# A change to a kernel

A Trainium2 kernel in raw Bass. Each change is traced through the code before it is run; then its result is given, and at the end why.

## The inputs

The reference program's inputs, by name, type and shape:

~~~text
x: float32 [4, 128, 128, 128]
L0_conv_A_kernel: float32 [128, 7, 7]
L0_conv_B_kernel: float32 [128, 7, 7]
L0_conv_gate_A_kernel: float32 [128, 7, 7]
L0_conv_gate_B_kernel: float32 [128, 7, 7]
L0_conv_W_out: float32 [128, 128]
L0_conv_b_out: float32 [128]
L1_conv_wf0: float32 [128, 128]
L1_conv_uf0: float32 [128, 128]
L1_conv_bf0: float32 [128]
L1_conv_wf1: float32 [128, 128]
L1_conv_uf1: float32 [128, 128]
L1_conv_bf1: float32 [128]
L1_conv_wi: float32 [128, 128]
L1_conv_ui: float32 [128, 128]
L1_conv_bi: float32 [128]
L1_conv_wo: float32 [128, 128]
L1_conv_uo: float32 [128, 128]
L1_conv_bo: float32 [128]
L1_conv_wc: float32 [128, 128]
L1_conv_uc: float32 [128, 128]
L1_conv_bc: float32 [128]
~~~

## The kernel

This version passes the check below. Parts that the changes do not touch are left out, as marked.

~~~python
from contextlib import ExitStack
import numpy as np
import concourse.bass as bass
from concourse import mybir
F32 = mybir.dt.float32
F16 = mybir.dt.float16
BF16 = mybir.dt.bfloat16
I32 = mybir.dt.int32
ALU = mybir.AluOpType
ACT = mybir.ActivationFunctionType
P = 128
B, HW, C = 4, 128, 128
T = 8
NT = HW // T
TILES = NT * NT
PH = T * T
K = 7
HALO = K // 2
UP, TP = NT + 2, NT + 1
PLANE = UP * TP
XP = NT * TP + NT
XROW = XP + 1
GC = 4
G = C // GC
GN_EPS = 1e-5
SCAN_EPS = 1e-6
STEPS = 8
PLAIN = 1.0 - 0.5 ** STEPS
SROWS = HW + T - 1
DIAGS = 2 * HW - 1
GATES = ("f0", "f1", "i", "o", "c")
NSIG = 4
NG = len(GATES)
W_EXP = 13
EXPONENT = 0x7F800000
TINY = 2.0 ** -100
CORNER = 2 * K - 1
SLOTS = 4
CONV_RING = 3
STAT_AHEAD = 2
TAP_GROUPS = (3, 5, 7, 9, 11, 13, 15)
W_MAX_GROUP = 17
def hold(engine, sem, value, held):
    engine.wait_ge(sem, value)
    engine.sem_inc(held, 1)
def kept_buffers(nc, ctx):
    def sb(name, shape, dtype=F32):
        return ctx.enter_context(nc.sbuf_tensor(name, shape, dtype))
    return {
        "kernels": sb("kernels", [P, 2, K * K]),
        "tap_sum": sb("tap_sum", [P, 1]),
        "corner_conv": sb("corner_conv", [P, K, K * B]),
        "bias": sb("gate_bias", [P, NG]),
        "ps_scale": sb("ps_scale", [P, 1]),
        "w_split": sb("gate_w_split", [P, 2, 2, NG, P], F16),
        "w_bias": sb("gate_w_bias", [P, NSIG * P], BF16),
    }
def stage1(nc, keep, x_tiles, toeplitz, corner_x, corner_kernels, lstm_w, lstm_b, lstm_b_row, conv_out, stats_out):
    with ExitStack() as ctx:
        def sb(name, shape):
            return ctx.enter_context(nc.sbuf_tensor(name, shape, F32))
        def sem(name):
            return ctx.enter_context(nc.semaphore(name))
        x_in = [sb(f"x_in{s}", [P, GC, B, PLANE]) for s in range(SLOTS)]
        toep = [sb(f"toep{s}", [P, GC, 2, P]) for s in range(SLOTS)]
        gate = [sb(f"gate{s}", [P, B * TILES]) for s in range(2)]
        prod = [sb(f"prod{s}", [P, 2, B * TILES]) for s in range(2)]
        soft = [sb(f"soft{s}", [P, 2 * B * TILES]) for s in range(2)]
        all_ones = sb("all_ones", [P, P])
        bn = sb("bn", [P, B, 6])
        mv = sb("mv", [P, B, 2])
        dev = sb("dev", [P, B])
        ssq = sb("ssq", [P, B])
# ... lines 74 to 83 left out
        bias_bf = ctx.enter_context(nc.sbuf_tensor("gate_bias_bf", [P, 3, NSIG * P], BF16))
        conv_ps = [ctx.enter_context(nc.psum_tensor(f"conv_ps{r}", [P, B * TILES], F32)) for r in range(CONV_RING)]
        mean_ps = ctx.enter_context(nc.psum_tensor("mean_ps", [P, 512], F32))
        ssq_ps = ctx.enter_context(nc.psum_tensor("ssq_ps", [P, 512], F32))
        x_loaded = [sem(f"x_loaded{s}") for s in range(SLOTS)]
# ... lines 89 to 109 left out
        soft_done = sem("soft_done")
        corner_loaded = sem("corner_loaded")
        w_loaded = sem("w_loaded")
        prepared = sem("prepared")
        w_part_max = sem("w_part_max")
        w_all_max = sem("w_all_max")
        block = ctx.enter_context(nc.Block())
        @block.sync
        def _(sp):
            def load(g):
                s = g % SLOTS
                used = GC * B * PLANE
                for half in range(2):
                    skip = half * (TP + 1)
                    src = x_tiles[g].rearrange("p c t -> p (c t)")[:, skip:used]
                    sp.dma_start(x_in[s][half * PH:(half + 1) * PH].rearrange("p c b t -> p (c b t)")[:, 0:used - skip],
                                 src).then_inc(x_loaded[s], 16)
                sp.dma_start(toep[s][:].rearrange("k c r m -> k (c r m)"), toeplitz[g]).then_inc(toep_loaded[s], 16)
            def store(g):
                s = g % SLOTS
                sp.wait_ge(rstd_ready, g + 1)
                sp.dma_start(stats_out[g:g + 1], shift_scale[s][0:1].rearrange("p k b -> p k b")
                             ).then_inc(stats_stored[s], 16)
                sp.wait_ge(soft_done, g + 1)
                sp.dma_start(conv_out[g * 2:g * 2 + 2].rearrange("q p t -> p q t"),
                             soft[g % 2][:].rearrange("p (q t) -> p q t", q=2)).then_inc(conv_stored[g % 2], 16)
            for g in range(2):
                load(g)
            sp.dma_start(corner[:], corner_x).then_inc(corner_loaded, 16)
            sp.dma_start(keep["kernels"][:], corner_kernels).then_inc(corner_loaded, 16)
            for g in range(2, SLOTS):
                load(g)
            sp.dma_start(w[:], lstm_w).then_inc(w_loaded, 16)
            sp.dma_start(keep["bias"][:], lstm_b).then_inc(w_loaded, 16)
            sp.dma_start(bias_row[:], lstm_b_row.partition_broadcast(P)).then_inc(w_loaded, 16)
            for g in range(G):
                if g + SLOTS < G:
                    sp.wait_ge(conv_done, GC * (g + 1))
                    load(g + SLOTS)
                if g >= 1:
                    store(g - 1)
            store(G - 1)
            for s in range(SLOTS):
                sp.wait_ge(stats_stored[s], 16 * (G // SLOTS))
            for s in range(2):
                sp.wait_ge(conv_stored[s], 16 * (G // 2))
        @block.gpsimd
        def _(pool):
            pool.memset(minus_half[:], -0.5).then_inc(half_set, 1)
            pool.wait_ge(half_set, 1)
            for g in range(G):
                s = g % SLOTS
                pool.wait_ge(var_ready, g + 1)
                if g >= SLOTS:
                    pool.wait_ge(stats_stored[s], 16 * (g // SLOTS))
                pool.tensor_tensor(shift_scale[s][:, 1, :], var_eps[g % 2][:], minus_half[:], ALU.pow
                                   ).then_inc(rstd_ready, 1)
                hold(pool, rstd_ready, g + 1, held)
                for b in range(B):
                    xs = x_in[s][:, :, b, 0:XP]
                    op = pool.tensor_scalar(xs, xs, shift_scale[s][:, 0, b:b + 1], shift_scale[s][:, 1, b:b + 1],
                                            ALU.add, ALU.mult)
                op.then_inc(normed, 1)
                if g == W_MAX_GROUP:
                    hold(pool, w_part_max, 1, held)
                    pool.partition_all_reduce(w_max[:, 1:2], w_max[:, 0:1], P, bass.bass_isa.ReduceOp.max
                                              ).then_inc(w_all_max, 1)
        @block.tensor
        def _(pe):
            def sum_of_means(g):
                pe.wait_ge(part_mean, g + 1)
                pe.matmul(mean_ps[:, 0:B], all_ones[:], mv[:, :, 0], start=True, stop=True).then_inc(sum_mean, 1)
            def sum_of_squares(g):
                pe.wait_ge(part_ssq, g + 1)
                pe.matmul(ssq_ps[:, 0:B], all_ones[:], ssq[:], start=True, stop=True).then_inc(sum_ssq, 1)
            def channel(g, c):
                m = g * GC + c
                if m >= CONV_RING:
                    pe.wait_ge(prod_done, m - CONV_RING + 1)
                for bb in range(0, B, 2):
                    for right in range(2):
                        rhs = tiles_of(x_in[g % SLOTS], c, bb, right)
                        mm = pe.matmul(conv_ps[m % CONV_RING][:, bb * TILES:(bb + 2) * TILES],
                                       toep[g % SLOTS][:, c, right, :], rhs, start=(right == 0), stop=(right == 1))
                mm.then_inc(conv_done, 1)
            pe.wait_ge(ones_set, 1)
            for g in range(STAT_AHEAD):
                sum_of_means(g)
                sum_of_squares(g)
            for g in range(G):
                pe.wait_ge(normed, g + 1)
                pe.wait_ge(toep_loaded[g % SLOTS], 16 * (g // SLOTS + 1))
                channel(g, 0)
                channel(g, 1)
                channel(g, 2)
                if g + STAT_AHEAD < G:
                    sum_of_means(g + STAT_AHEAD)
                channel(g, 3)
                if g + STAT_AHEAD < G:
                    sum_of_squares(g + STAT_AHEAD)
        @block.scalar
        def _(act):
            def sigmoid(g, c):
                m = g * GC + c
                main = slice(c % 2 * PH, c % 2 * PH + PH)
                other = slice(PH - c % 2 * PH, P - c % 2 * PH)
                act.wait_ge(conv_done, m + 1)
                act.activation(gate[c // 2][main], conv_ps[m % CONV_RING][other], ACT.Sigmoid).then_inc(gate_done, 1)
            def exp_log(g):
                act.preload_act_table_set("natural_log_exp_and_others")
                act.wait_ge(abs_done, g + 1)
                act.activation(soft[g % 2][:], soft[g % 2][:], ACT.Exp, scale=-1.0).then_inc(exp_done, 1)
                act.wait_ge(exp_done, g + 1)
                act.activation(soft[g % 2][:], soft[g % 2][:], ACT.Ln, bias=1.0).then_inc(log_done, 1)
            act.preload_act_table_set("sigmoid_and_others")
            for g in range(G):
                sigmoid(g, 0)
                sigmoid(g, 1)
                if g:
                    exp_log(g - 1)
                    act.preload_act_table_set("sigmoid_and_others")
                sigmoid(g, 2)
                sigmoid(g, 3)
            exp_log(G - 1)
        @block.vector
        def _(dve):
            def part_means(g):
                s = g % SLOTS
                dve.wait_ge(x_loaded[s], 32 * (g // SLOTS + 1))
                for b in range(B):
                    half = x_in[s][:, :, b, 0:NT * TP].rearrange("p c (u t) -> p c u t", t=TP)
                    op = dve.bn_stats(bn[:, b, :], half[:, :, 0:NT:2, 0:NT])
                op.then_inc(bn_done, 1)
                dve.wait_ge(bn_done, g + 1)
                for b in range(B):
                    op = dve.bn_aggr(mv[:, b, :], bn[:, b, :])
                op.then_inc(part_mean, 1)
            def part_squares(g):
                s = g % SLOTS
                dve.wait_ge(sum_mean, g + 1)
                if g >= SLOTS:
                    dve.wait_ge(normed, g - SLOTS + 1)
                    dve.wait_ge(stats_stored[s], 16 * (g // SLOTS))
                dve.tensor_scalar(shift_scale[s][:, 0, :], mean_ps[:, 0:B], -1.0 / P, None, ALU.mult
                                  ).then_inc(dev_step, 1)
                dve.wait_ge(dev_step, 3 * g + 1)
                dve.tensor_tensor(dev[:], mv[:, :, 0], shift_scale[s][:, 0, :], ALU.add).then_inc(dev_step, 1)
                dve.wait_ge(dev_step, 3 * g + 2)
                dve.tensor_tensor(dev[:], dev[:], dev[:], ALU.mult).then_inc(dev_step, 1)
                dve.wait_ge(dev_step, 3 * g + 3)
                dve.tensor_tensor(ssq[:], dev[:], mv[:, :, 1], ALU.add).then_inc(part_ssq, 1)
            def variance(g):
                dve.wait_ge(sum_ssq, g + 1)
                if g >= 2:
                    dve.wait_ge(rstd_ready, g - 1)
                dve.tensor_scalar(var_eps[g % 2][:], ssq_ps[:, 0:B], 1.0 / P, GN_EPS, ALU.mult, ALU.add
                                  ).then_inc(var_ready, 1)
            def multiply(g, c):
                m = g * GC + c
                main = slice(c % 2 * PH, c % 2 * PH + PH)
                dve.wait_ge(gate_done, m + 1)
                dve.tensor_tensor(prod[g % 2][main, c // 2], conv_ps[m % CONV_RING][main], gate[c // 2][main], ALU.mult
                                  ).then_inc(prod_done, 1)
            def flat(g):
                return prod[g % 2][:].rearrange("p q t -> p (q t)")
            def absolute(g):
                dve.wait_ge(prod_done, GC * (g + 1))
                if g >= 2:
                    dve.wait_ge(conv_stored[g % 2], 16 * (g // 2))
                dve.tensor_scalar(soft[g % 2][:].bitcast(I32), flat(g).bitcast(I32), 0x7FFFFFFF, None,
                                  ALU.bitwise_and).then_inc(abs_done, 1)
            def softplus(g):
                dve.wait_ge(log_done, g + 1)
                dve.scalar_tensor_tensor(out=soft[g % 2][:], in0=flat(g), scalar=0.0, in1=soft[g % 2][:],
                                         op0=ALU.max, op1=ALU.add).then_inc(soft_done, 1)
            chained = [0]
            def chain(op):
                chained[0] += 1
                op.then_inc(prepared, 1)
                dve.wait_ge(prepared, chained[0])
# ... lines 290 to 302 left out
            def largest_weights():
                dve.wait_ge(w_loaded, 48)
                chain(dve.tensor_scalar(w_abs[:].bitcast(I32), w[:].bitcast(I32), 0x7FFFFFFF, None, ALU.bitwise_and))
                dve.tensor_reduce(w_max[:, 0:1], w_abs[:], mybir.AxisListType.X, ALU.max).then_inc(w_part_max, 1)
                dve.memset(keep["w_bias"][:], 0.0)
            def weight_scale():
                dve.wait_ge(w_all_max, 1)
                chain(dve.tensor_scalar(w_max[:, 2:3], w_max[:, 1:2], TINY, None, ALU.max))
                chain(dve.tensor_scalar(w_max[:, 3:4].bitcast(I32), w_max[:, 2:3].bitcast(I32), EXPONENT, None,
                                        ALU.bitwise_and))
                chain(dve.reciprocal(w_max[:, 2:3], w_max[:, 3:4]))
                chain(dve.tensor_scalar(w_scale[:], w_max[:, 2:3], 2.0 ** W_EXP, None, ALU.mult))
                chain(dve.tensor_scalar(keep["ps_scale"][:], w_max[:, 3:4], 2.0 ** -W_EXP, None, ALU.mult))
            def split_weights():
                chain(dve.tensor_scalar(w[:], w[:], w_scale[:, 0:1], None, ALU.mult))
                hi, lo = (keep["w_split"][:, q].rearrange("p a g m -> p (a g m)") for q in range(2))
                chain(dve.tensor_copy(hi, w[:]))
                chain(dve.tensor_tensor(lo, w[:], hi, ALU.subtract))
            def split_bias():
                chain(dve.tensor_scalar(bias_row[:], bias_row[:], w_scale[:, 0:1], None, ALU.mult))
                chain(dve.tensor_copy(bias_bf[:, 0], bias_row[:]))
                chain(dve.tensor_tensor(bias_rest[:, 0], bias_row[:], bias_bf[:, 0], ALU.subtract))
                chain(dve.tensor_copy(bias_bf[:, 1], bias_rest[:, 0]))
                chain(dve.tensor_tensor(bias_rest[:, 1], bias_rest[:, 0], bias_bf[:, 1], ALU.subtract))
                chain(dve.tensor_copy(bias_bf[:, 2], bias_rest[:, 1]))
                for q in range(3):
                    row = slice(32 * q, 32 * q + 1)
                    op = dve.tensor_copy(keep["w_bias"][row, :], bias_bf[row, q])
                chain(op)
            def extra(g):
                if g in TAP_GROUPS:
                    corner_taps(TAP_GROUPS.index(g))
                elif g == W_MAX_GROUP:
                    largest_weights()
                elif g == W_MAX_GROUP + 4:
                    weight_scale()
                elif g == W_MAX_GROUP + 5:
                    split_weights()
                elif g == W_MAX_GROUP + 6:
                    split_bias()
            dve.memset(all_ones[:], 1.0).then_inc(ones_set, 1)
            for g in range(STAT_AHEAD):
                part_means(g)
                part_squares(g)
                variance(g)
            for g in range(G):
                multiply(g, 0)
                if g + STAT_AHEAD < G:
                    part_means(g + STAT_AHEAD)
                multiply(g, 1)
                extra(g)
                if g:
                    softplus(g - 1)
                multiply(g, 2)
                if g + STAT_AHEAD < G:
                    part_squares(g + STAT_AHEAD)
                multiply(g, 3)
                absolute(g)
                if g + STAT_AHEAD < G:
                    variance(g + STAT_AHEAD)
            softplus(G - 1)
def tiles_of(x, c, b, right):
    rows = x[:, c, b:b + 2, right * TP:(right + NT) * TP].rearrange("p b (u t) -> p b u t", t=TP)
    return rows[:, :, :, 0:NT]
CHUNK = T // 2
CHUNKS = 2 * T
RING = 4
BANKS = 4
UNITS = CHUNKS * CHUNK // 2
S_LEN = (T - 1) * 2 * HW + T - 1 + HW * HW
def corner_phases(chunk):
    i, half = divmod(chunk, 2)
    if i <= HALO:
        th, row = 0, i + HALO
    elif i >= T - HALO:
        th, row = NT - 1, i - (T - HALO)
    else:
        return None
    if half == 0:
        return th, row, 0, HALO, HALO + 1, 0
    return th, row, 1, 0, HALO, NT - 1
def stage2(nc, keep, ln, conv, stats, x_res, w_out, b_out, group_mean, out, x2_last):
    with ExitStack() as ctx:
        def sb(name, shape):
            return ctx.enter_context(nc.sbuf_tensor(name, shape, F32))
        def sem(name):
            return ctx.enter_context(nc.semaphore(name))
        h_in = [sb(f"h_in{s}", [P, CHUNK, TILES]) for s in range(RING)]
        x_in = [sb(f"xr_in{s}", [P, CHUNK * TILES]) for s in range(RING)]
# ... lines 392 to 396 left out
        bias = sb("bias2", [P, 1])
# ... lines 398 to 409 left out
        ps = [ctx.enter_context(nc.psum_tensor(f"y_ps{s}", [P, 2 * TILES], F32)) for s in range(BANKS)]
        small_ps = ctx.enter_context(nc.psum_tensor("small_ps", [P, 512], F32))
# ... lines 412 to 414 left out
        x_loaded = [sem(f"xr_loaded{s}") for s in range(RING)]
# ... lines 416 to 432 left out
        ln_ready = sem("ln_ready")
        acc = keep["corner_conv"]
        block = ctx.enter_context(nc.Block())
        GRANT = 2 * RING
        IMAGES = 2
        TURNS = B // IMAGES
        def patches_before(chunk):
            return sum(corner_phases(c) is not None for c in range(chunk))
        PATCHES = patches_before(CHUNKS)
        @block.sync
        def _(sp):
            for q in range(2):
                sp.dma_start(gn[:, q, :], stats[:, q, :].unsqueeze(1).broadcast_to([G, GC, B])
                             ).then_inc(gn_loaded, 16)
            sp.dma_start(w_raw[:], w_out).then_inc(small_loaded, 16)
            sp.dma_start(avg[:], group_mean).then_inc(small_loaded, 16)
            sp.dma_start(b_col[:], b_out).then_inc(small_loaded, 16)
            with sp.Fori(0, TURNS) as turn:
                for image in range(IMAGES):
                    b = turn * IMAGES + image
                    for chunk in range(CHUNKS):
                        s = chunk % RING
                        sp.wait_ge(y_used, (b * CHUNKS + chunk) * 2 + (GRANT - 2 * RING + 2))
                        sp.dma_start(h_in[s][:], conv[:, chunk * CHUNK:(chunk + 1) * CHUNK, bass.ds(b, 1), :]
                                     .rearrange("c j b t -> c (j b) t")).then_inc(h_loaded[s], 16)
                        sp.dma_start(x_in[s][:], x_res[bass.ds(b, 1), :, chunk * CHUNK * TILES:(chunk + 1) * CHUNK * TILES]
                                     .rearrange("b c t -> (b c) t")).then_inc(x_loaded[s], 16)
        @block.tensor
        def _(pe):
            pe.wait_ge(weights_ready, 1)
            pe.matmul(small_ps[:, 0:1], w_plain[:], eps_col[:], start=True, stop=True).then_inc(bias_ps, 1)
            with pe.Fori(0, TURNS) as turn:
                for image in range(IMAGES):
                    for chunk in range(CHUNKS):
                        n = (turn * IMAGES + image) * CHUNKS + chunk
                        if corner_phases(chunk) is None:
                            pe.wait_ge(h_loaded[chunk % RING],
                                       ((turn * IMAGES + image) * (CHUNKS // RING) + chunk // RING + 1) * 16)
                        else:
                            pe.wait_ge(patched, (turn * IMAGES + image) * PATCHES + patches_before(chunk) + 1)
                        for half in range(2):
                            bank = (2 * chunk + half) % BANKS
                            pe.wait_ge(y_used, 2 * n + (half + 1 + GRANT - BANKS))
                            pe.matmul(ps[bank][:], w_plain[:], h_in[chunk % RING][:, 2 * half:2 * half + 2, :],
                                      start=True, stop=True).then_inc(y_done, 1)
            pe.wait_ge(stat_step, 1)
            pe.matmul(small_ps[:, 4:4 + B], avg[:], mv[:, :, 0], start=True, stop=True).then_inc(stat_ps, 1)
            pe.wait_ge(stat_step, 5)
            pe.matmul(small_ps[:, 8:8 + B], avg[:], dev[:], start=True, stop=True).then_inc(stat_ps, 1)
        @block.gpsimd
        def _(pool):
            pool.memset(minus_half[:], -0.5)
            pool.wait_ge(factor_ready, 1)
            with pool.Fori(0, TURNS) as turn:
                for image in range(IMAGES):
                    b = turn * IMAGES + image
                    for chunk in range(CHUNKS):
                        s = chunk % RING
                        phases = corner_phases(chunk)
                        if phases is None:
                            continue
                        hold(pool, h_loaded[s], (b * (CHUNKS // RING) + chunk // RING + 1) * 16, held)
                        th, row, j0, col, count, tw = phases
                        k = 2 * (b * PATCHES + patches_before(chunk))
                        cell = h_in[s][:, j0:j0 + count, (th + tw) % NT * NT + th]
                        fac = factor[:, row, col:col + count, bass.ds(b, 1)].rearrange("p k b -> p (k b)")
                        pool.tensor_scalar(cell, cell, SCAN_EPS, None, ALU.add).then_inc(patch, 1)
                        pool.wait_ge(patch, k + 1)
                        pool.tensor_tensor(cell, cell, fac, ALU.mult).then_inc(patch, 1)
                        hold(pool, patch, k + 2, held)
                        pool.tensor_scalar(cell, cell, SCAN_EPS, None, ALU.subtract).then_inc(patched, 1)
            pool.wait_ge(var_ready, 1)
            pool.tensor_tensor(ln[:, 1, :], var_eps[:], minus_half[:], ALU.pow).then_inc(ln_ready, 1)
            pool.wait_ge(ln_ready, 1)
        @block.scalar
        def _(act):
            act.wait_ge(corner_gate, 1)
            act.activation(zed[:], acc[:].rearrange("p i j -> p (i j)"), ACT.Sigmoid).then_inc(corner_sig, 1)
            act.wait_ge(corner_a, 1)
            a = acc[:].rearrange("p i j -> p (i j)")
            act.activation(zed[:], a, ACT.Sigmoid)
            act.activation(cc[:], a, ACT.Sigmoid, scale=-1.0).then_inc(corner_sig, 1)
            for b in range(B):
                image = b % IMAGES
                act.wait_ge(y_used, GRANT + (b + 1) * UNITS)
                rows = skewed[image][:, 0:(HW + T - 1) * HW].rearrange("p (r t i) -> p r t i", t=NT, i=T)
                for k in range(T - 1):
                    op = act.copy(rows[:, k, :, k + 1:T], rows[:, HW + k, :, k + 1:T])
                op.then_inc(folded, 1)
                act.wait_ge(folded, b + 1)
                if b == B - 1:
                    break
                for q in range(4):
                    r0, r1 = q * HW // 4, (q + 1) * HW // 4
                    act.dma_start(out[:, b, r0:r1, :].rearrange("c r i -> c (r i)"),
                                  skewed[image][:, r0 * HW:r1 * HW]).then_inc(stored[image], 16)
            for image, images in enumerate((2, 1)):
                act.wait_ge(stored[image], 16 * 4 * (images + 1))
        @block.vector
        def _(dve):
            steps = [0]
            def chain(op):
                steps[0] += 1
                op.then_inc(prep, 1)
                dve.wait_ge(prep, steps[0])
            dve.sem_inc(y_used, GRANT)
            for image in range(IMAGES):
                dve.sem_inc(stored[image], 16 * 4)
            dve.memset(eps_col[:], SCAN_EPS)
            dve.wait_ge(small_loaded, 48)
            dve.tensor_scalar(w_plain[:], w_raw[:], PLAIN, None, ALU.mult).then_inc(weights_ready, 1)
            dve.wait_ge(gn_loaded, 32)
            chain(dve.tensor_scalar(shift[:], gn[:, 0, :], keep["tap_sum"][:, 0:1], None, ALU.mult))
# ... lines 546 to 552 left out
            flat = acc[:].rearrange("p i (j b) -> p (i j) b", b=B)
            dve.tensor_tensor(flat, zed[:].rearrange("p (k b) -> p k b", b=B), kern, ALU.mult).then_inc(corner_a, 1)
            dve.wait_ge(corner_sig, 2)
            fac = factor[:].rearrange("p i j b -> p (i j b)")
# ... lines 557 to 565 left out
            def target(image, chunk, half, j):
                i, jj = chunk // 2, chunk % 2 * CHUNK + 2 * half + j
                start = (i + jj) * HW + i
                return skewed[image][:, start:start + HW * HW].rearrange("p (u r t i) -> p u r t i", r=T, t=NT, i=T)
            def bank_stats(b, image, chunk, half):
                src = target(image, chunk, half, 0)[:, :, 0:2, :, 0]
                unit = 2 * chunk + half
                out = bn[:, bass.ds(b, 1), unit, :].rearrange("p b s -> p (b s)")
                dve.bn_stats(out, src)
            with dve.Fori(0, TURNS) as turn:
                for image in range(IMAGES):
                    b = turn * IMAGES + image
                    dve.wait_ge(stored[image], turn * 64 + 64)
                    for chunk in range(CHUNKS):
                        s = chunk % RING
                        dve.wait_ge(x_loaded[s], (b * (CHUNKS // RING) + chunk // RING + 1) * 16)
                        for half in range(2):
                            unit = 2 * chunk + half
# ... lines 584 to 599 left out
            dve.engine_nop().then_inc(prep, 1)
            dve.wait_ge(prep, steps[0] + 1)
            for b in range(B):
                op = dve.bn_aggr(mv[:, b, :], bn[:, b].rearrange("p n s -> p (n s)"))
            op.then_inc(stat_step, 1)
            dve.wait_ge(stat_ps, 1)
            dve.tensor_scalar(ln[:, 0, :], small_ps[:, 4:4 + B], -1.0, None, ALU.mult).then_inc(stat_step, 1)
            dve.wait_ge(stat_step, 2)
            dve.tensor_tensor(dev[:], mv[:, :, 0], ln[:, 0, :], ALU.add).then_inc(stat_step, 1)
            dve.wait_ge(stat_step, 3)
            dve.tensor_tensor(dev[:], dev[:], dev[:], ALU.mult).then_inc(stat_step, 1)
            dve.wait_ge(stat_step, 4)
            dve.tensor_tensor(dev[:], dev[:], mv[:, :, 1], ALU.add).then_inc(stat_step, 1)
            dve.wait_ge(stat_ps, 2)
            dve.tensor_scalar(var_eps[:], small_ps[:, 8:8 + B], GN_EPS, None, ALU.add).then_inc(var_ready, 1)
ROWS = 8
X2_SLOTS = 3
H_SLOTS = 2
NORM_ROW = 3
SPLIT_SLOTS = 4
AHEAD = 3
MERGED = 10
DIRECT = 72
GRID = 1.5 * 2.0 ** 13
BIAS_ROWS = 65
def diagonal(d):
    return max(0, d - (HW - 1)), HW - abs(HW - 1 - d)
def lstm_steps():
    steps, before, last = [], [], {}
    for d in range(DIAGS):
        n = diagonal(d)[1]
        for b0, b1 in [(0, B)] if n <= MERGED else [(0, B // 2), (B // 2, B)]:
            before.append(max(last[b] for b in range(b0, b1)) if d else None)
            steps.append((d, b0, b1))
            for b in range(b0, b1):
                last[b] = len(steps) - 1
    return steps, before
def stage3(nc, prepared, ln, x2_last, out):
    steps, before = lstm_steps()
    last_step_of = {d: k for k, (d, _, _) in enumerate(steps)}
    blocks = [(d0, min(ROWS, DIAGS - d0)) for d0 in range(0, DIAGS, ROWS)]
    with ExitStack() as ctx:
        def sb(name, shape, dtype=F32):
            return ctx.enter_context(nc.sbuf_tensor(name, shape, dtype))
        def sem(name):
            return ctx.enter_context(nc.semaphore(name))
        w_split, w_bias, bias, ps_scale = prepared["w_split"], prepared["w_bias"], prepared["bias"], prepared["ps_scale"]
        ones = sb("ones", [P, 2 * HW], BF16)
        xhat = [sb(f"xhat{s}", [P, ROWS, B, HW]) for s in range(X2_SLOTS)]
# ... lines 649 to 659 left out
        ps = [ctx.enter_context(nc.psum_tensor(f"gates_ps{s}", [P, NG + 1, 2 * HW], F32)) for s in range(2)]
        states_clear = sem("states_clear")
        x2_loaded = [sem(f"x2_loaded{s}") for s in range(X2_SLOTS)]
# ... lines 663 to 665 left out
        xhat_ready = sem("xhat_ready")
# ... lines 667 to 673 left out
        A_STEP, A_SIG, A_CAND, A_TANH = 3, 1, 2, 3
        C_STEP, C_KEPT, C_PAIR, C_CELL = 4, 1, 3, 4
        H_STEP, H_OUT, H_HI, H_LO = 3, 1, 2, 3
        def packed(t, k):
            d, b0, b1 = steps[k]
            cols = (b1 - b0) * diagonal(d)[1]
            if len(t.shape) == 3:
                return t[:, :, 0:cols].rearrange("p g (b n) -> p g b n", b=b1 - b0)
            return t[:, 0:cols].rearrange("p (b n) -> p b n", b=b1 - b0)
        def columns(t, k):
            d, b0, b1 = steps[k]
            return t[:, 0:(b1 - b0) * diagonal(d)[1]]
        def x_row(k):
            d, b0, b1 = steps[k]
            i0, n = diagonal(d)
            return xhat[d // ROWS % X2_SLOTS][:, d % ROWS, b0:b1, i0:i0 + n]
        def x_half(k, half):
            d, b0, b1 = steps[k]
            i0, n = diagonal(d)
            return x_split[:, d % SPLIT_SLOTS, half, b0:b1, i0:i0 + n]
        def summed(k):
            d = steps[k][0] + 1
            return d < DIAGS and not MERGED < diagonal(d)[1] <= DIRECT
        def sums_through(k):
            return sum(summed(q) for q in range(k + 1))
        def alternate(k):
            return k + 1 < len(steps) and before[k + 1] is not None and before[k + 1] < k
        block = ctx.enter_context(nc.Block())
        def span(blk):
            d0, rows = blocks[blk]
            if d0 < HW:
                return 0, d0 + rows
            return d0 - (HW - 1), HW
        def h_here(k):
            d, b0, b1 = steps[k]
            i0, n = diagonal(d)
            return h_rows[d // ROWS % H_SLOTS][:, b0:b1, d % ROWS, i0:i0 + n]
        def last_of_block(blk):
            d0, rows = blocks[blk]
            return last_step_of[d0 + rows - 1]
        @block.sync
        def _(sp):
            def load(blk):
                d0, rows = blocks[blk]
                c0, c1 = span(blk)
                s = blk % X2_SLOTS
                if blk >= X2_SLOTS:
                    sp.wait_ge(x_lo_ready, last_of_block(blk - X2_SLOTS) + 1)
                if blk >= HW // ROWS:
                    turned = blk - HW // ROWS
                    sp.wait_ge(h_added[turned % H_SLOTS], 16 * (turned // H_SLOTS + 1))
                r0 = d0 % HW
                for b in range(B - 1):
                    sp.dma_start(xhat[s][:, 0:rows, b, c0:c1], out[:, b, r0:r0 + rows, c0:c1]
                                 ).then_inc(x2_loaded[s], 16)
                last = x2_last[:, r0 * HW:(r0 + rows) * HW].rearrange("p (r i) -> p r i", i=HW)
                sp.dma_start(xhat[s][:, 0:rows, B - 1, c0:c1], last[:, :, c0:c1]).then_inc(x2_loaded[s], 16)
            load(0)
            load(1)
            for q in range(4):
                r0, r1 = q * HW // 4, (q + 1) * HW // 4
                sp.dma_start(out[:, B - 1, r0:r1, :].rearrange("c r i -> c (r i)"), x2_last[:, r0 * HW:r1 * HW]
                             ).then_inc(x2_stored, 16)
            for blk in range(2, len(blocks)):
                load(blk)
        @block.gpsimd
        def _(pool):
            def normalise(blk):
                d0, rows = blocks[blk]
                c0, c1 = span(blk)
                s = blk % X2_SLOTS
                pool.wait_ge(x2_loaded[s], 16 * B * (blk // X2_SLOTS + 1))
                for b in range(B):
                    x = xhat[s][:, 0:rows, b, c0:c1]
                    op = pool.tensor_scalar(x, x, ln[:, 0, b:b + 1], ln[:, 1, b:b + 1], ALU.add, ALU.mult)
                op.then_inc(xhat_ready, 1)
            def clear_left(blk):
                d0, rows = blocks[blk]
                s = blk % H_SLOTS
                if blk >= H_SLOTS:
                    pool.wait_ge(h_added[s], 16 * (blk // H_SLOTS))
                i0, i1 = max(0, diagonal(d0 - H_SLOTS * ROWS)[0]), diagonal(d0 + rows - 1)[0]
                pool.memset(h_rows[s][:, :, :, i0:i1], 0.0).then_inc(h_cleared, 1)
            def add_rows(blk):
                d0, rows = blocks[blk]
                s = blk % H_SLOTS
                r0 = d0 % HW
                pool.wait_ge(h_done, H_STEP * last_of_block(blk) + H_OUT)
                if blk == 0:
                    pool.wait_ge(x2_stored, 64)
                if blk >= HW // ROWS:
                    turned = blk - HW // ROWS
                    pool.wait_ge(h_added[turned % H_SLOTS], 16 * (turned // H_SLOTS + 1))
                pool.dma_start(out[:, :, r0:r0 + rows, :].rearrange("c b r i -> c b (r i)"),
                               h_rows[s][:, :, 0:rows].rearrange("p b r i -> p b (r i)"), accum_op=ALU.add
                               ).then_inc(h_added[s], 16)
            normalise(0)
            for blk in range(len(blocks)):
                if blk >= HW // ROWS:
                    clear_left(blk)
                if blk + 1 < len(blocks):
                    normalise(blk + 1)
                add_rows(blk)
            for s in range(H_SLOTS):
                pool.wait_ge(h_added[s], 16 * sum(blk % H_SLOTS == s for blk in range(len(blocks))))
        @block.tensor
        def _(pe):
            pe.wait_ge(states_clear, 1)
            for k, (d, b0, b1) in enumerate(steps):
                i0, n = diagonal(d)
                gate_ps = {g: packed(ps[k % 2][:, q, :], k) for q, g in enumerate(GATES)}
                def product(g, part, w_half, rhs, start=False, stop=False):
                    return pe.matmul(gate_ps[g], w_split[:, w_half, part, GATES.index(g), :], rhs,
                                     start=start, stop=stop, skip_group_check=True)
                if k >= 2:
                    pe.wait_ge(act_done, A_STEP * (k - 2) + A_CAND)
                for q, g in enumerate(GATES[:NSIG]):
                    pe.matmul(columns(ps[k % 2][:, q, :], k), w_bias[0:BIAS_ROWS, q * P:(q + 1) * P],
                              columns(ones[0:BIAS_ROWS], k), start=(q % 2 == 0), stop=False, skip_group_check=True)
                pe.wait_ge(x_lo_ready, k + 1)
                x_hi, x_lo = x_half(k, 0), x_half(k, 1)
                for g in GATES:
                    product(g, 0, 0, x_hi, start=(g == "c"))
                    product(g, 0, 0, x_lo)
                    product(g, 0, 1, x_hi)
                prev = h_split[(d + 1) % 2]
                if before[k] is not None:
                    pe.wait_ge(h_done, H_STEP * before[k] + H_HI)
                up, left = ([prev[:, half, b0:b1, i0 + q:i0 + q + n] for half in range(2)] for q in range(2))
                summing = before[k] is not None and summed(before[k])
                cells_of = {"f0": [up], "f1": [left], "i": [up, left], "o": [up, left], "c": [up, left]}
                direct = ("f0", "f1") if summing else ("f0", "f1", "i", "o", "c")
                for g in direct:
                    for hi, _ in cells_of[g]:
                        product(g, 1, 0, hi)
                        product(g, 1, 1, hi)
                if before[k] is not None:
                    pe.wait_ge(h_done, H_STEP * before[k] + H_LO)
                for g in direct:
                    for _, lo in cells_of[g]:
                        done = product(g, 1, 0, lo, stop=(lo is cells_of[g][-1][1]))
                    if g in ("o", "c"):
                        done.then_inc(gates_done, 1)
                if summing:
                    pe.wait_ge(sums_done, sums_through(before[k]))
                    hi, lo = hsum[:, 0, b0:b1, i0:i0 + n], hsum[:, 1, b0:b1, i0:i0 + n]
                    for g in ("i", "o", "c"):
                        product(g, 1, 0, hi)
                        product(g, 1, 1, hi)
                        done = product(g, 1, 0, lo, stop=True)
                        if g != "i":
                            done.then_inc(gates_done, 1)
        @block.scalar
        def _(act):
            def x_high(k):
                act.wait_ge(xhat_ready, steps[k][0] // ROWS + 1)
                act.copy(x_half(k, 0), x_row(k)).then_inc(x_hi_ready, 1)
            act.preload_act_table_set("sigmoid_and_others")
            for k in range(AHEAD):
                x_high(k)
            for k, (d, b0, b1) in enumerate(steps):
                i0, n = diagonal(d)
                s = k % 2
                if k >= 2:
                    act.wait_ge(h_done, H_STEP * (k - 2) + H_OUT)
                act.wait_ge(gates_done, 2 * k + 1)
                cols = (b1 - b0) * n
                act.activation(gates[s][:, :, 0:cols], ps[s][:, 0:NSIG, 0:cols], ACT.Sigmoid,
                               scale=ps_scale[:, 0:1]).then_inc(act_done, 1)
                act.wait_ge(gates_done, 2 * k + 2)
                act.activation(columns(cand[s], k), columns(ps[s][:, NSIG, :], k), ACT.Tanh,
                               bias=bias[:, NSIG:NSIG + 1], scale=ps_scale[:, 0:1]).then_inc(act_done, 1)
                if k + AHEAD < len(steps):
                    x_high(k + AHEAD)
                act.wait_ge(cell_done, C_STEP * k + C_CELL)
                act.activation(packed(tanh_c[s], k), cell[d % 2][:, b0:b1, 1 + i0:1 + i0 + n], ACT.Tanh
                               ).then_inc(act_done, 1)
        @block.vector
        def _(dve):
            def x_low(k):
                dve.wait_ge(x_hi_ready, k + 1)
                dve.tensor_tensor(x_half(k, 1), x_row(k), x_half(k, 0), ALU.subtract).then_inc(x_lo_ready, 1)
            for t in (cell[0], cell[1], h_split[0], h_split[1], hsum, h_rows[0], h_rows[1]):
                dve.memset(t[:], 0.0)
# ... lines 858 to 860 left out
            def kept_parts(k):
                d, b0, b1 = steps[k]
                i0, n = diagonal(d)
                dve.wait_ge(act_done, A_STEP * k + A_SIG)
                up = cell[(d + 1) % 2][:, b0:b1, i0:i0 + n]
                up_left = bass.AP(up.tensor, up.offset, [up.ap[0], [1, 2], *up.ap[1:]])
                dve.tensor_tensor(packed(kept[k % 2], k), packed(gates[k % 2][:, 0:2], k), up_left, ALU.mult
                                  ).then_inc(cell_done, 1)
            def kept_sums(k):
                dve.wait_ge(cell_done, C_STEP * k + C_KEPT)
                dve.tensor_tensor(columns(kept_sum[k % 2], k), columns(kept[k % 2][:, 0], k),
                                  columns(kept[k % 2][:, 1], k), ALU.add).then_inc(cell_done, 1)
            def new_part(k):
                dve.wait_ge(act_done, A_STEP * k + A_CAND)
                dve.tensor_tensor(columns(new[k % 2], k), columns(gates[k % 2][:, 2], k), columns(cand[k % 2], k),
                                  ALU.mult).then_inc(cell_done, 1)
            def cells(k):
                d, b0, b1 = steps[k]
                i0, n = diagonal(d)
                dve.wait_ge(cell_done, C_STEP * k + C_PAIR)
                dve.tensor_tensor(cell[d % 2][:, b0:b1, 1 + i0:1 + i0 + n], packed(kept_sum[k % 2], k),
                                  packed(new[k % 2], k), ALU.add).then_inc(cell_done, 1)
            def h_and_its_high(k):
                d, b0, b1 = steps[k]
# ... lines 885 to 888 left out
                if row == 0 and b0 == 0:
                    if blk >= H_SLOTS:
                        dve.wait_ge(h_added[blk % H_SLOTS], 16 * (blk // H_SLOTS))
                    if blk >= HW // ROWS:
                        dve.wait_ge(h_cleared, blk - HW // ROWS + 1)
                dve.tensor_tensor(h_here(k), packed(gates[k % 2][:, 3], k), packed(tanh_c[k % 2], k),
                                  ALU.mult).then_inc(h_done, 1)
                if d + 1 < DIAGS:
                    dve.wait_ge(h_done, H_STEP * k + H_OUT)
                    dve.tensor_scalar(h_split[d % 2][:, 0, b0:b1, here], h_here(k), GRID, GRID,
                                      ALU.add, ALU.subtract).then_inc(h_done, 1)
            def h_low(k):
                d, b0, b1 = steps[k]
                i0, n = diagonal(d)
                here = slice(1 + i0, 1 + i0 + n)
                if d + 1 < DIAGS:
                    dve.wait_ge(h_done, H_STEP * k + H_HI)
                    dve.tensor_tensor(h_split[d % 2][:, 1, b0:b1, here], h_here(k),
                                      h_split[d % 2][:, 0, b0:b1, here], ALU.subtract).then_inc(h_done, 1)
            def h_sums(k):
                d, b0, b1 = steps[k]
                if summed(k):
                    j0, m = diagonal(d + 1)
                    split = h_split[d % 2]
                    dve.wait_ge(h_done, H_STEP * k + H_LO)
                    dve.tensor_tensor(hsum[:, :, b0:b1, j0:j0 + m], split[:, :, b0:b1, j0:j0 + m],
                                      split[:, :, b0:b1, 1 + j0:1 + j0 + m], ALU.add).then_inc(sums_done, 1)
            kept_parts(0)
            for k, (d, _, _) in enumerate(steps):
# ... lines 918 to 935 left out
def build(nc, out, x_tiles, toeplitz, x_res, corner_x, corner_kernels, w_out, b_out, group_mean, lstm_w, lstm_b, lstm_b_row):
    conv = nc.dram_tensor("conv_scratch", (G * 2, P, B * TILES), F32, kind="Internal").ap()
    stats = nc.dram_tensor("stats_scratch", (G, 2, B), F32, kind="Internal").ap()
    with ExitStack() as ctx:
        ln = ctx.enter_context(nc.sbuf_tensor("ln", [P, 2, B], F32))
        kept = kept_buffers(nc, ctx)
        stage1(nc, kept, x_tiles, toeplitz, corner_x, corner_kernels, lstm_w, lstm_b, lstm_b_row, conv, stats)
        x2_last = ctx.enter_context(nc.sbuf_tensor("skewed_last", [P, S_LEN], F32))
        stage2(nc, kept, ln, conv.rearrange("q (h ph) (b t) -> (q h) ph b t", h=2, b=B), stats, x_res,
               w_out, b_out, group_mean, out, x2_last)
        stage3(nc, kept, ln, x2_last, out)
def skew_index():
    u, th = np.meshgrid(np.arange(UP), np.arange(TP), indexing="ij")
    return th % NT, (u - th) % NT
def skewed_tiles(x):
    shifted = np.roll(x, (HALO, HALO), (1, 2)).reshape(B, NT, T, NT, T, C)
    th, tw = skew_index()
    tiles = shifted[:, th, :, tw]
    tiles = tiles.reshape(UP, TP, B, T, T, G, GC).transpose(5, 3, 4, 6, 2, 0, 1)
    return np.ascontiguousarray(tiles.reshape(G, PH, GC * B, PLANE))
def toeplitz_of(main, gate):
    out = np.zeros((C, 2, T, T, 2, 2, T, T), main.dtype)
    for down in range(2):
        for i in range(T):
            for io in range(T):
                p = io + 2 * HALO - (T * down + i)
                if not 0 <= p < K:
                    continue
                for right in range(2):
                    for j in range(T):
                        for jo in range(T):
                            q = jo + 2 * HALO - (T * right + j)
                            if 0 <= q < K:
                                out[0::2, down, i, j, right, 0, io, jo] = main[0::2, p, q]
                                out[0::2, down, i, j, right, 1, io, jo] = gate[0::2, p, q]
                                out[1::2, down, i, j, right, 0, io, jo] = gate[1::2, p, q]
                                out[1::2, down, i, j, right, 1, io, jo] = main[1::2, p, q]
    return np.ascontiguousarray(out.reshape(G, GC, P, 2 * P).swapaxes(1, 2).reshape(G, P, GC * 2 * P))
def skewed_residual(x):
    th, tw = skew_index()
    tiles = x.reshape(B, NT, T, NT, T, C)[:, th[:NT, :NT], :, tw[:NT, :NT]]
    return np.ascontiguousarray(tiles.transpose(2, 5, 3, 4, 0, 1).reshape(B, C, PH * TILES))
def corner_region(x):
    at = np.arange(-2 * HALO, 2 * HALO + 1) % HW
    return np.ascontiguousarray(x[:, at][:, :, at].transpose(3, 1, 2, 0).reshape(C, CORNER, CORNER * B))
def unskew(out):
    i = np.arange(HW)
    r = (i[:, None] + i[None, :]) % HW
    return np.ascontiguousarray(out[:, :, r, i[:, None]].transpose(1, 2, 3, 0))
def kernel(**inputs):
# ... lines 986 to 988 left out
    c0, c1 = "L0_conv_", "L1_conv_"
    arrays = {
        "x_tiles": skewed_tiles(a["x"]),
# ... lines 992 to 1004 left out
    args = {k: nc.dram_tensor(k, v.shape, mybir.dt.from_np(v.dtype), kind="ExternalInput").ap()
            for k, v in arrays.items()}
    out = nc.dram_tensor("out", (C, B, HW, HW), F32, kind="ExternalOutput").ap()
# ... lines 1008 to 1011 left out
~~~

## The check

Each version is built for the chip and then run in the instruction-level simulator with its race detector on. The run must end, and the outputs must be finite and agree with the reference within bounds. A version can fail by a data race, a semaphore race, a deadlock, NaN or inf, wrong values, a read of memory that it has not written, or a refusal by the build. The simulator fills memory that was never written with NaN and refuses most reads of bytes that still belong to an earlier tile.

## Change 1, to the kernel above

~~~diff
--- before.py
+++ after.py
@@ -61,7 +61,7 @@
             return ctx.enter_context(nc.sbuf_tensor(name, shape, F32))
         def sem(name):
             return ctx.enter_context(nc.semaphore(name))
-        x_in = [sb(f"x_in{s}", [P, GC, B, PLANE]) for s in range(SLOTS)]
+        x_in = [sb(f"x_in{s}", [P, GC, B, XROW]) for s in range(SLOTS)]
         toep = [sb(f"toep{s}", [P, GC, 2, P]) for s in range(SLOTS)]
         gate = [sb(f"gate{s}", [P, B * TILES]) for s in range(2)]
         prod = [sb(f"prod{s}", [P, 2, B * TILES]) for s in range(2)]
@@ -118,12 +118,7 @@
         def _(sp):
             def load(g):
                 s = g % SLOTS
-                used = GC * B * PLANE
-                for half in range(2):
-                    skip = half * (TP + 1)
-                    src = x_tiles[g].rearrange("p c t -> p (c t)")[:, skip:used]
-                    sp.dma_start(x_in[s][half * PH:(half + 1) * PH].rearrange("p c b t -> p (c b t)")[:, 0:used - skip],
-                                 src).then_inc(x_loaded[s], 16)
+                sp.dma_start(x_in[s][:].rearrange("p c b t -> p (c b t)"), x_tiles[g]).then_inc(x_loaded[s], 16)
                 sp.dma_start(toep[s][:].rearrange("k c r m -> k (c r m)"), toeplitz[g]).then_inc(toep_loaded[s], 16)
             def store(g):
                 s = g % SLOTS
@@ -235,7 +230,7 @@
         def _(dve):
             def part_means(g):
                 s = g % SLOTS
-                dve.wait_ge(x_loaded[s], 32 * (g // SLOTS + 1))
+                dve.wait_ge(x_loaded[s], 16 * (g // SLOTS + 1))
                 for b in range(B):
                     half = x_in[s][:, :, b, 0:NT * TP].rearrange("p c (u t) -> p c u t", t=TP)
                     op = dve.bn_stats(bn[:, b, :], half[:, :, 0:NT:2, 0:NT])
@@ -268,6 +263,8 @@
                 m = g * GC + c
                 main = slice(c % 2 * PH, c % 2 * PH + PH)
                 dve.wait_ge(gate_done, m + 1)
+                if c == 0 and g >= 2:
+                    dve.wait_ge(soft_done, g - 1)
                 dve.tensor_tensor(prod[g % 2][main, c // 2], conv_ps[m % CONV_RING][main], gate[c // 2][main], ALU.mult
                                   ).then_inc(prod_done, 1)
             def flat(g):
@@ -351,12 +348,12 @@
                     part_means(g + STAT_AHEAD)
                 multiply(g, 1)
                 extra(g)
+                if g + STAT_AHEAD < G:
+                    part_squares(g + STAT_AHEAD)
+                multiply(g, 2)
+                multiply(g, 3)
                 if g:
                     softplus(g - 1)
-                multiply(g, 2)
-                if g + STAT_AHEAD < G:
-                    part_squares(g + STAT_AHEAD)
-                multiply(g, 3)
                 absolute(g)
                 if g + STAT_AHEAD < G:
                     variance(g + STAT_AHEAD)
@@ -504,6 +501,8 @@
             pool.wait_ge(var_ready, 1)
             pool.tensor_tensor(ln[:, 1, :], var_eps[:], minus_half[:], ALU.pow).then_inc(ln_ready, 1)
             pool.wait_ge(ln_ready, 1)
+            pool.tensor_tensor(ln[:, 0, :], ln[:, 0, :], ln[:, 1, :], ALU.mult).then_inc(ln_ready, 1)
+            pool.wait_ge(ln_ready, 2)
         @block.scalar
         def _(act):
             act.wait_ge(corner_gate, 1)
@@ -615,7 +614,7 @@
 ROWS = 8
 X2_SLOTS = 3
 H_SLOTS = 2
-NORM_ROW = 3
+NORM_ROW = 1
 SPLIT_SLOTS = 4
 AHEAD = 3
 MERGED = 10
@@ -738,15 +737,6 @@
                 load(blk)
         @block.gpsimd
         def _(pool):
-            def normalise(blk):
-                d0, rows = blocks[blk]
-                c0, c1 = span(blk)
-                s = blk % X2_SLOTS
-                pool.wait_ge(x2_loaded[s], 16 * B * (blk // X2_SLOTS + 1))
-                for b in range(B):
-                    x = xhat[s][:, 0:rows, b, c0:c1]
-                    op = pool.tensor_scalar(x, x, ln[:, 0, b:b + 1], ln[:, 1, b:b + 1], ALU.add, ALU.mult)
-                op.then_inc(xhat_ready, 1)
             def clear_left(blk):
                 d0, rows = blocks[blk]
                 s = blk % H_SLOTS
@@ -767,12 +757,9 @@
                 pool.dma_start(out[:, :, r0:r0 + rows, :].rearrange("c b r i -> c b (r i)"),
                                h_rows[s][:, :, 0:rows].rearrange("p b r i -> p b (r i)"), accum_op=ALU.add
                                ).then_inc(h_added[s], 16)
-            normalise(0)
             for blk in range(len(blocks)):
                 if blk >= HW // ROWS:
                     clear_left(blk)
-                if blk + 1 < len(blocks):
-                    normalise(blk + 1)
                 add_rows(blk)
             for s in range(H_SLOTS):
                 pool.wait_ge(h_added[s], 16 * sum(blk % H_SLOTS == s for blk in range(len(blocks))))
@@ -825,10 +812,20 @@
                             done.then_inc(gates_done, 1)
         @block.scalar
         def _(act):
+            def normalise(blk, b):
+                d0, rows = blocks[blk]
+                c0, c1 = span(blk)
+                s = blk % X2_SLOTS
+                act.wait_ge(x2_loaded[s], 16 * B * (blk // X2_SLOTS + 1))
+                x = xhat[s][:, 0:rows, b, c0:c1]
+                act.activation(x, x, ACT.Identity, bias=ln[:, 0, b:b + 1], scale=ln[:, 1, b:b + 1]
+                               ).then_inc(xhat_ready, 1)
             def x_high(k):
-                act.wait_ge(xhat_ready, steps[k][0] // ROWS + 1)
+                act.wait_ge(xhat_ready, B * (steps[k][0] // ROWS + 1))
                 act.copy(x_half(k, 0), x_row(k)).then_inc(x_hi_ready, 1)
             act.preload_act_table_set("sigmoid_and_others")
+            for b in range(B):
+                normalise(0, b)
             for k in range(AHEAD):
                 x_high(k)
             for k, (d, b0, b1) in enumerate(steps):
@@ -845,6 +842,9 @@
                                bias=bias[:, NSIG:NSIG + 1], scale=ps_scale[:, 0:1]).then_inc(act_done, 1)
                 if k + AHEAD < len(steps):
                     x_high(k + AHEAD)
+                blk, row = divmod(d, ROWS)
+                if b0 == 0 and 0 <= row - NORM_ROW < B and blk + 1 < len(blocks):
+                    normalise(blk + 1, row - NORM_ROW)
                 act.wait_ge(cell_done, C_STEP * k + C_CELL)
                 act.activation(packed(tanh_c[s], k), cell[d % 2][:, b0:b1, 1 + i0:1 + i0 + n], ACT.Tanh
                                ).then_inc(act_done, 1)
@@ -951,8 +951,11 @@
     shifted = np.roll(x, (HALO, HALO), (1, 2)).reshape(B, NT, T, NT, T, C)
     th, tw = skew_index()
     tiles = shifted[:, th, :, tw]
-    tiles = tiles.reshape(UP, TP, B, T, T, G, GC).transpose(5, 3, 4, 6, 2, 0, 1)
-    return np.ascontiguousarray(tiles.reshape(G, PH, GC * B, PLANE))
+    tiles = tiles.reshape(UP, TP, B, T, T, G, GC).transpose(5, 3, 4, 6, 2, 0, 1).reshape(G, PH, GC * B, PLANE)
+    out = np.zeros((G, 2, PH, GC * B, XROW), x.dtype)
+    for half in range(2):
+        out[:, half, :, :, 0:XP] = tiles[..., half * (TP + 1):half * (TP + 1) + XP]
+    return out.reshape(G, P, GC * B * XROW)
 def toeplitz_of(main, gate):
     out = np.zeros((C, 2, T, T, 2, 2, T, T), main.dtype)
     for down in range(2):
~~~

### Trace

**Step 1. The diff, hunk by hunk.**
- H1: `x_in` planes shrink from PLANE = 18·17 = 306 to XROW = 289 words.
- H2: `load` uses one 128-partition DMA, so `x_loaded[s]` rises by 16 instead of 32.
- H3: `part_means` waits for 16·(g//4+1).
- H4: `multiply(g, 0)` waits for `soft_done` ≥ g−1 from g = 2.
- H5: `part_squares(g+2)` moves before `multiply(g, 2)`; `softplus(g-1)` moves after `multiply(g, 3)`.
- H6: in stage 2, pool multiplies `ln[:, 0]` by `ln[:, 1]`; `ln_ready` reaches 2.
- H7: NORM_ROW goes from 3 to 1.
- H8: pool's `normalise` and its calls go, with its `x2_loaded` wait and `xhat_ready` increment.
- H9: ACT gets `normalise(blk, b)`, with four `xhat_ready` increments per block; `x_high` waits for B·(block+1).
- H10: the host array `x_tiles` becomes (G, 128, 16·289).

**Step 2. H1, H2 and H10: sizes and contents.** XP = 16·17+16 = 288, and XROW = 289. The destination row is 4·4·289 = 4624 words. `out.reshape(G, P, GC * B * XROW)` gives `x_tiles[g]` as [128, 4624]. The shapes agree.

Do the contents match the old layout? The old lower half held flat element e+18 at e, so plane word t was tile word t+18. The new one copies `tiles[..., 18:306]`, 288 words, to 0:288. That is the same for t < 288, and the upper half copies 0:288. The partition order (half, PH) matches the old `half * PH` slices.

Does a read go past the row? `tiles_of` with right = 1 slices 17:289, which fits 289 exactly. With u = 15 it reads words 272 to 287. Statistics use 0:272 and pool uses 0:XP = 288. Word 288 is a host zero that the DMA also writes. The smaller plane holds every read.

**Step 3. H2 and H3: counts.** Slot 0 sees g = 0, 4, 8, …, 28; waits are 16, 32, 48, …, 128, one DMA each. `load(g+4)` is issued after `conv_done` ≥ 4(g+1). Those convolutions followed `normed`, which followed `var_ready`, which followed the statistics reads. So two loads of one slot are never in flight on that semaphore. The Trainium skill's DMA page says that only the full 16 means the data has landed, and 16 per DMA is what is awaited. Pool starts behind `var_ready`, after DVE's load wait. Closed.

**Step 4. H5: can `part_squares(g+2)` block before `multiply(g, 2)`?** It waits for `sum_mean` ≥ g+3. PE issues that after `channel(g, 2)`, m = 4g+2, which waits for `prod_done` ≥ 4g: all of group g−1. `sum_of_means(g+2)` needs `part_mean` ≥ g+3, issued on DVE after `multiply(g, 0)`. Both precede the new place. For g = 0, `channel(0, 2)` has no ring wait.

For g ≥ 2 it also waits for `normed` ≥ g−1 and for the statistics of store(g−2). SP reaches that in trip g−1 after `conv_done` ≥ 4g (group g−1 convolved) and after store(g−3), which needs `soft_done` ≥ g−2, met by softplus(g−3) in DVE iteration g−2. The statistics DMA itself needs only `rstd_ready` ≥ g−1. Trip g = 29 asks for group 31: store(27) in SP trip 28, no load wait since 32 is not below G. Nothing waits on `multiply(g, 2)`.

**Step 5. H5: the rest of the cycle.** `channel(g, 3)` needs `prod_done` ≥ 4g+1, from `multiply(g, 0)`. ACT's `sigmoid(g, 2)` is behind `exp_log(g-1)`, which needs `abs_done` ≥ g, from `absolute(g-1)`, the previous iteration. Softplus(g−1) waits for `log_done` ≥ g, already ahead of sigmoid(g, 2) on ACT. `absolute(g)` needs `conv_stored` of group g−2; its store waits for `soft_done` ≥ g−1, from softplus(g−2) in iteration g−1. No loop forms. At g = 17, `largest_weights` still precedes part_squares(19), which itself waits for `normed` ≥ 16 and whose `sum_mean` comes behind PE's wait for `normed` ≥ 18, while pool holds after `normed` reaches 18. No deadlock here either.

**Step 6. H4 and H5: who still reads `prod`?** Softplus(g−1) reads `prod[(g-1)%2]`, and `multiply(g+1, 0)` overwrites the same buffer. At g+1 the wait is `soft_done` ≥ g. Softplus(g−1) is the g-th, so it has completed. For g+1 = 2 the wait is 1, softplus(0), issued in iteration 1. For g+1 = 31 it is 30, softplus(29). Channels 1 to 3 follow that wait on the same queue. Group 1 uses an untouched buffer. `soft[g%2]` is protected by the `conv_stored` wait in `absolute`.

**Step 7. H5: shared small buffers.** `mean_ps` is rewritten by `sum_of_means(g+2)` behind `part_mean` ≥ g+3; DVE's read for g+1 was awaited through `dev_step` earlier. `ssq` is rewritten after `variance(g+1)` waited for `sum_ssq` ≥ g+2, so PE has read it. `ssq_ps` is rewritten behind `part_ssq` ≥ g+3, after `variance(g+1)` on DVE's FIFO and the `dev_step` waits. `shift_scale` is guarded by `normed` and `stats_stored`. `corner_taps` is partly left out and is not judged.

**Step 8. H6: is `ln[:, 0]` free to be overwritten?** DVE writes −mean there and reads it for `dev`, bringing `stat_step` to 3, and waits for 3 before the later operations that raise `var_ready`. Pool waits for `var_ready`, writes `ln[:, 1]`, waits for `ln_ready` ≥ 1, then multiplies. Operands are SBUF, and `wait_ge(ln_ready, 2)` ends the stream before stage 3. Slot 0 is −mean·rstd and slot 1 is rstd.

**Step 9. H9: is the ACT operation right and legal?** The Trainium skill's ScalarE page gives `func(scale * in + bias)`, with [128,1] operands allowed. Identity gives rstd·x − mean·rstd = (x − mean)·rstd, equal to pool's add-then-multiply up to rounding. The same page says identity is filler in every table set, so `sigmoid_and_others` serves it. The region is `xhat[s][:, 0:rows, b, c0:c1]`, exactly what `load` writes, for all four b.

**Step 10. H7 and H9: does every block get normalised in time?** Rows 1 to 4 with b0 = 0 give b = 0 to 3, once each, since a split diagonal has one b0 = 0 step. With d = 1 to 4, block 1 is done; `xhat_ready` goes from 4 to 8. The earliest `x_high` into the next block is at row 5 in the one-step-per-diagonal region (5+3 = 8), and it waits for 8. In split regions it comes later. Middle: d = 121 to 124 (block 15) normalise block 16, count 68. Last: d = 241 to 244 normalise block 31, count 128 = 4·32; block 31 starts at d = 248. In blocks 0 and 30, where merging and splitting mix, row 4 still comes before. The copy waits for ACT's completions, so the read is not stale.

**Step 11. H8 and H9: can ACT wait for a load for ever?** At d = 8·blk+1 it needs load(blk+1). SP needs `x_lo_ready` through block blk−2, long consumed, and from block 16 the add of block blk−15. For block 16 that is add 0, which needs `h_done` of block 0 and `x2_stored`. All lie in the past. Pool's `add_rows` uses none of the removed waits.

Can a reload meet normalisation? Load(blk+3) waits for the last `x_lo_ready` of blk, behind `x_hi_ready`, behind all four `xhat_ready` increments. DVE's `x_low` reads behind `x_hi_ready`. `act_done` is not touched, so A_STEP = 3 holds. The DVE driving loop is left out; no printed line uses another `xhat_ready` wait or NORM_ROW on DVE.

**Step 12. Weighing.** No fault was found. The riskiest new access is `multiply(g, 0)` over a product buffer whose softplus now comes later; `dve.wait_ge(soft_done, g - 1)` closes it. Next is ACT's in-place write of `xhat`, closed by its `x2_loaded` wait and the B·(block+1) count. The forecast is a pass; what remains is the left-out lines and the change of rounding.

Verdict before the run: it passes the check (chance of passing: 91 in 100).

### Result

The version passed the check. It also gave the right result on a Trainium2 chip.

## Why change 1 passed

A near version deadlocked:

~~~text
DeadlockException: Deadlock detected!
simulate(): machine quiescent with 55 timeline(s) still parked — deadlock:
  core 0 I-27463: parked on SemWait { wait: SyncWait { sync_type: semaphore, id: 175, ant_name: Some("xhat_ready"), wait_mode: sem_ge_imm, wait_value: Some(8), wait_reg: None }, receive_overhead_ns: 8 }
  core 0 I-32173: parked on SemWait { wait: SyncWait { sync_type: semaphore, id: 176, ant_name: Some("x_hi_ready"), wait_mode: sem_ge_imm, wait_value: Some(9), wait_reg: None }, receive_overhead_ns: 7 }
[cut]
~~~

From that version to this one:

~~~diff
--- before.py
+++ after.py
@@ -615,5 +615,5 @@
 X2_SLOTS = 3
 H_SLOTS = 2
-NORM_ROW = 2
+NORM_ROW = 1
 SPLIT_SLOTS = 4
 AHEAD = 3
~~~

The tightest place is the in-order ACT stream of stage 3. In each iteration `x_high(k + AHEAD)` stands before the new `normalise(blk + 1, row - NORM_ROW)`, so a diagonal's normalisation cannot help the `x_high` of the same iteration.

Steps 0 to 9 are one per diagonal. At d = 5, `x_high(8)` reaches block 1 and waits for `B * (8 // ROWS + 1)` = 8. Block 0 gave four increments. With `NORM_ROW = 1`, diagonals 1 to 4 give the other four before that wait.

With `NORM_ROW = 2` the calls fall on d = 2 to 5. At d = 5 the count is 7, and the increment that would make 8 stands behind the wait on the same engine. The message shows this: I-27463 is parked on `xhat_ready` at 8, and I-32173 on `x_hi_ready` at 9, which is `x_low(8)` waiting for that copy. That these two are the ACT copy and the DVE subtraction is read from the values; the message names no engine.

The deciding rule comes from the code: the fourth call must precede row ROWS − AHEAD = 5 where diagonals are single steps. The passing version also gave the right result on the chip; the near version on a chip is not run.

The trace in hindsight. The forecast was right. Step 10 decided it: it found the first crossing, "(5+3 = 8)", and the count of 8 reached by d = 4. It did not remark that one row later would deadlock.

Step 10 is false in one place: "In blocks 0 and 30, where merging and splitting mix". Diagonals up to 9 and from 245 are single steps, so block 0 is wholly merged; blocks 1 and 30 mix. The conclusion stands.

Steps 7 and 11 set aside the left-out `corner_taps` lines and DVE driving loop; the pass settles those doubts and the rounding for this run.

To carry over. When work moves into an in-order engine stream that also waits for its results a fixed number of steps ahead, count the increments issued before the earliest such wait, in the region with the fewest steps per block, and check which of the two stands first within one iteration.
